# A change to a kernel

A Trainium2 kernel in raw Bass for eight cores. Each change is traced through the code before it is run; then its result is given, and at the end why.

## The inputs

From the reference program:

~~~python
kernel_name = 'mk_prb_d1_jaxref_1024_a6f9cf'
def setup_inputs(seed: int = 0):
    np.random.seed(seed)
    _w = jnp.asarray
    def _L0_attn_setup():
        import jax, jax.numpy as jnp
        import numpy as np
        D_MODEL = 1024
        N_HEADS = 16
        HEAD_DIM = D_MODEL // N_HEADS
        B, N = (4, 4096)
        EPS = 1e-06
        def _feature_map(x):
            return jnp.where(x > 0, x + 1.0, jnp.exp(x))
        key = jax.random.key(seed)
        ks = jax.random.split(key, 9)
        s = 1.0 / np.sqrt(D_MODEL)
        return {'x': jax.random.normal(ks[0], (B, N, D_MODEL), jnp.float32), 'Wq': jax.random.normal(ks[1], (D_MODEL, D_MODEL), jnp.float32) * s, 'bq': jax.random.normal(ks[2], (D_MODEL,), jnp.float32) * 0.02, 'Wk': jax.random.normal(ks[3], (D_MODEL, D_MODEL), jnp.float32) * s, 'bk': jax.random.normal(ks[4], (D_MODEL,), jnp.float32) * 0.02, 'Wv': jax.random.normal(ks[5], (D_MODEL, D_MODEL), jnp.float32) * s, 'bv': jax.random.normal(ks[6], (D_MODEL,), jnp.float32) * 0.02, 'Wo': jax.random.normal(ks[7], (D_MODEL, D_MODEL), jnp.float32) * s, 'bo': jax.random.normal(ks[8], (D_MODEL,), jnp.float32) * 0.02}
    _L0_attn_in = _L0_attn_setup()
    def _L0_ffn_setup():
        import jax, jax.numpy as jnp
        import numpy as np
        DIM = 1024
        DEPTH = 7
        PAR = 8
        N_NODES = 2 ** (DEPTH + 1) - 1
        WIDTH = PAR * N_NODES
        key = jax.random.key(seed)
        k1, k2, k3, k4 = jax.random.split(key, 4)
        init_k = float(np.sqrt(1.0 / DIM))
        init_k2 = float(np.sqrt(1.0 / ((DEPTH + 1) * PAR)))
        oldx = jax.random.normal(k1, (4, 2048, DIM), dtype=jnp.float32)
        W_in = jax.random.uniform(k2, (WIDTH, DIM), jnp.float32, -init_k, init_k)
        b_in = jax.random.uniform(k3, (WIDTH,), jnp.float32, -init_k, init_k)
        W_out = jax.random.uniform(k4, (DIM, WIDTH), jnp.float32, -init_k2, init_k2)
        return {'oldx': oldx, 'W_in': W_in, 'b_in': b_in, 'W_out': W_out}
    _L0_ffn_in = _L0_ffn_setup()
    _d = {
        "L0_attn_x": _L0_attn_in["x"],
        "L0_attn_Wq": _L0_attn_in["Wq"],
        "L0_attn_bq": _L0_attn_in["bq"],
        "L0_attn_Wk": _L0_attn_in["Wk"],
        "L0_attn_bk": _L0_attn_in["bk"],
        "L0_attn_Wv": _L0_attn_in["Wv"],
        "L0_attn_bv": _L0_attn_in["bv"],
        "L0_attn_Wo": _L0_attn_in["Wo"],
        "L0_attn_bo": _L0_attn_in["bo"],
        "L0_ffn_W_in": _L0_ffn_in["W_in"],
        "L0_ffn_b_in": _L0_ffn_in["b_in"],
        "L0_ffn_W_out": _L0_ffn_in["W_out"],
    }
    _x0 = _d["L0_attn_x"]
    _d["L0_attn_x"] = jax.random.normal(jax.random.fold_in(jax.random.key(seed), 1), (16, 2048, 1024), dtype=_x0.dtype)
    del _x0
    return _d
~~~

## The kernel

This version passes the check below.

~~~python
import numpy as np
import ml_dtypes
import concourse.bass as bass
import concourse.mybir as mybir
from concourse.bass_utils import run_bass_kernel_spmd
F32 = mybir.dt.float32
BF16 = mybir.dt.bfloat16
AF = mybir.ActivationFunctionType
ALU = mybir.AluOpType
NCORES = 8
D = 1024
SEQ = 2048
TPB = 16
NB = 2
NT = TPB * NB
NG = 4
GROUPS = NB * NG
NH = 16
PAR = 8
NNODES = 255
NF = 4
TD = 6
EPS_LN = 1e-5
EPS_AT = 1e-6
SET_LN = "natural_log_exp_and_others"
SET_SILU = "silu_and_others"
def _chunk_col(tree, node):
    if node < 15:
        return 0, 15 * tree + node
    bits = []
    while node > 30:
        bits.append(node % 2 == 0)
        node = (node - 1) // 2
    chunk = 1
    for right in reversed(bits):
        chunk = 2 * chunk + int(right)
    return chunk, 16 * tree + node - 15
def _path_tables():
    path = np.zeros((128, 256), dtype=np.float32)
    thr = np.full((128, 2), -0.5, dtype=np.float32)
    for tree in range(PAR):
        for node in range(31):
            chunk, col = _chunk_col(tree, node)
            n = node
            rights = 0
            while n > 0:
                up = (n - 1) // 2
                right = n == 2 * up + 2
                path[_chunk_col(tree, up)[1], 128 * chunk + col] = 1.0 if right else -1.0
                rights += int(right)
                n = up
            thr[col, chunk] = rights - 0.5
    return path, thr
def ring_table():
    order = []
    take = order.append
    for g in range(GROUPS):
        for pr in range(4):
            if g == 1 and pr == 2:
                take(("bd", g, 0))
            take(("q", g, pr))
        for p in range(PAR):
            take(("l", g, p))
            if g == NG:
                take(("m", g, p))
        for i in range(4):
            take(("o", g, i))
    return {key: ((2 + k) % 3, order[k - 3] if k >= 3 else None) for k, key in enumerate(order)}
def build_nc():
    nc = bass.Bass("TRN2", target_bir_lowering=False)
    def din(name, shape):
        return nc.dram_tensor(name, shape, F32, kind="ExternalInput").ap()
    x_d = din("x", [NT * 128, D])
    y_d = nc.dram_tensor("y", [NT * 128, D], F32, kind="ExternalOutput").ap()
    wq_d = din("wqt", [D, D])
    wk_d = din("wkt", [D, D])
    wv_d = din("wvt", [D, D])
    wo_d = din("wot", [D, D])
    win_d = din("wint", [D, 2048])
    wout_d = din("woutt", [2048, D])
    bk_d = din("bk", [1, D])
    bv_d = din("bv", [2, 512])
    bcol_d = din("bcol", [128, 24])
    nrm_d = nc.dram_tensor("nrm", [128, 512], F32, kind="Internal").ap()
    path_np, thr_np = _path_tables()
    ident_d = nc.inline_tensor(np.eye(128, dtype=ml_dtypes.bfloat16), name="identc").ap()
    path_d = nc.inline_tensor(path_np.astype(ml_dtypes.bfloat16), name="pathc").ap()
    thr_d = nc.inline_tensor(thr_np, name="thrc").ap()
    def sb(name, cols, dt):
        return nc.alloc_sbuf_tensor(name, [128, cols], dt).ap()
    s_kvw = sb("s_kvw", 16384, BF16)
    s_wq = sb("s_wq", 8192, BF16)
    s_wo = sb("s_wo", 8192, BF16)
    s_win = sb("s_win", 16384, BF16)
    s_xnt = [sb(f"s_xnt{g}", 4096, BF16) for g in range(GROUPS)]
    s_x = [sb(f"s_x{i}", D, F32) for i in range(3)]
    s_phi = sb("s_phi", 4096, BF16)
    s_msk = sb("s_msk", 8192, BF16)
    s_xn = [sb(f"s_xn{i}", D, BF16) for i in range(2)]
    s_ident = sb("s_ident", 128, BF16)
    s_path = sb("s_path", 256, BF16)
    s_kb = [sb(f"s_kb{b}", 64, BF16) for b in range(NB)]
    s_rn3 = sb("s_rn3", 1024, F32)
    s_bv = sb("s_bv", 512, F32)
    s_thr = sb("s_thr", 2, F32)
    s_bcol = sb("s_bcol", 24, F32)
    s_bq1 = sb("s_bq1", 8, F32)
    s_nb = sb("s_nb", 16, F32)
    s_cns = sb("s_cns", 3, F32)
    s_st = [sb(f"s_st{i}", 12, F32) for i in range(2)]
    s_mv = [sb(f"s_mv{i}", 2, F32) for i in range(2)]
    s_rs = [sb(f"s_rs{i}", 2, F32) for i in range(2)]
    s_wk = s_kvw[:, 0:8192]
    s_wv = s_kvw[:, 8192:16384]
    s_wout = s_kvw
    s_bk1 = s_phi[:, 0:2048].bitcast(F32)
    s_e = s_phi[:, 2048:3072]
    s_phik = [s_msk[:, 0:1024], s_msk[:, 1024:2048]]
    s_v = [s_msk[:, 2048:3104], s_msk[:, 3104:4160]]
    s_kf = s_msk[:, 4160:6208].bitcast(F32)
    s_kvs = s_msk[:, 7152:8192].bitcast(F32)
    kvs3 = s_kvs.rearrange("p (j m) -> p j m", j=8)
    f_x = [s_wq[:, 2048 * i:2048 * (i + 1)].bitcast(F32) for i in range(NF)]
    f_kf = [s_win[:, 2048 * i:2048 * (i + 1)].bitcast(F32) for i in range(NF)]
    f_phik = [s_win[:, 8192 + 1024 * i:8192 + 1024 * (i + 1)] for i in range(NF)]
    f_xn = [s_win[:, 12288 + 1024 * i:12288 + 1024 * (i + 1)] for i in range(NF)]
    f_v = [s_wo[:, 1056 * i:1056 * (i + 1)] for i in range(NF)]
    f_e = [s_wo[:, 4224 + 1024 * i:4224 + 1024 * (i + 1)] for i in range(2)]
    s_bd = [s_phi[:, 3072:4096], s_xn[0]]
    s_tmp = [s_rn3[:, 0:512], s_msk[:, 5120:6144].bitcast(F32)]
    s_dec = s_msk[:, 1536:2048]
    s_sil = [s_xn[1], s_bv.bitcast(BF16)]
    SCALED = (2, 0, 1, 3)
    s_nrm = s_rn3[:, 0:512]
    def rn_of(g, pr):
        if g == 0:
            k = SCALED.index(pr)
            return s_kvw[:, 8192 + 2048 * k:8192 + 2048 * (k + 1)].bitcast(F32)
        if pr < 2:
            return s_xnt[g - 1][:, 2048 * pr:2048 * (pr + 1)].bitcast(F32)
        return s_msk[:, 6144:8192].bitcast(F32) if pr == 2 else s_rn3
    pp = [nc.alloc_psum_tensor(f"p{i}", [128, 1024], F32).ap() for i in range(4)]
    ppb = [p.bitcast(BF16) for p in pp]
    def bank(i):
        return pp[i // 2][:, 512 * (i % 2):512 * (i % 2 + 1)]
    def bank_b(i):
        return ppb[i // 2][:, 1024 * (i % 2):1024 * (i % 2 + 1)]
    def heads(buf):
        return buf.rearrange("p (h j) -> p h j", h=NH)
    def x_of(t):
        return f_x[t] if t < NF else s_x[(t - NF) % 3]
    def xn_of(t):
        return f_xn[t] if t < NF else s_xn[t % 2]
    def kf_of(t):
        return f_kf[t] if t < NF else s_kf
    def e_of(t):
        return f_e[t % 2] if t < NF else s_e
    def phik_of(t):
        return f_phik[t] if t < NF else s_phik[t % 2]
    def v_of(t):
        return f_v[t] if t < NF else s_v[t % 2]
    def xnt3(t):
        return s_xnt[t // 4].rearrange("p (c j) -> p c j", c=8)[
            :, :, 128 * (t % 4):128 * (t % 4 + 1)]
    ring = ring_table()
    def sem(name):
        return nc.semaphore(name).__enter__()
    d_xf = [sem(f"d_xf{t}") for t in range(NF)]
    d_x = [sem(f"d_x{i}") for i in range(3)]
    d_y = [sem(f"d_y{i}") for i in range(3)]
    d_xt = [sem(f"d_xt{i}") for i in range(2)]
    d_ident, d_bk, d_bv, d_cst = sem("d_ident"), sem("d_bk"), sem("d_bv"), sem("d_cst")
    d_wk = [sem(f"d_wk{c}") for c in range(8)]
    d_wv = [sem(f"d_wv{c}") for c in range(8)]
    d_wo, d_wq, d_win = sem("d_wo"), sem("d_wq"), sem("d_win")
    d_wout = [sem(f"d_wout{i}") for i in range(5)]
    d_nrm = sem("d_nrm")
    d_rn = [sem(f"d_rn{pr}") for pr in range(4)]
    v_cns, v_st, v_mv, v_xn = sem("v_cns"), sem("v_st"), sem("v_mv"), sem("v_xn")
    v_kf, v_phik, v_bk1, v_bq1 = sem("v_kf"), sem("v_phik"), sem("v_bk1"), sem("v_bq1")
    v_kb, v_tmp, v_bd, v_bdt = sem("v_kb"), sem("v_tmp"), sem("v_bd"), sem("v_bdt")
    a_ln, a_rs, a_xt, a_e = sem("a_ln"), sem("a_rs"), sem("a_xt"), sem("a_e")
    a_v, a_kvs, a_m = sem("a_v"), sem("a_kvs"), sem("a_m")
    t_xt, t_k, t_v, t_kv = sem("t_xt"), sem("t_k"), sem("t_v"), sem("t_kv")
    t_bdt, t_m = sem("t_bdt"), sem("t_m")
    g_zero = sem("g_zero")
    t_q, t_n, t_l, t_c, t_oa, t_o = (sem(n) for n in ("t_q", "t_n", "t_l", "t_c", "t_oa", "t_o"))
    a_q, a_nl, a_rn, a_silu = sem("a_q"), sem("a_nl"), sem("a_rn"), sem("a_silu")
    v_qmin, v_phi, v_qn, v_dec = sem("v_qmin"), sem("v_phi"), sem("v_qn"), sem("v_dec")
    v_on, v_rt, v_lf, v_msk, v_y = (sem(n) for n in ("v_on", "v_rt", "v_lf", "v_msk", "v_y"))
    v_nb = sem("v_nb")
    def loads_x(s):
        return 16 * ((s - NF) // 3 + 1)
    def buf_x(s):
        return (s - NF) % 3
    def stores_y(s):
        return 16 * (1 + sum(1 for r in range(NT, s) if buf_x(r) == buf_x(s)))
    def chunk_of(c):
        return s_msk[:, 512 * c:512 * (c + 1)]
    LOADS_WO = 16 * 8
    def xt_ready(eng, t):
        if t < TD:
            eng.wait_ge(a_xt, t + 1)
        else:
            eng.wait_ge(d_xt[t % 2], 16 * ((t - TD) // 2 + 1))
    def prog_sync():
        Y = nc.sync
        for t in range(NF):
            Y.dma_start(out=f_x[t], in_=x_d[128 * t:128 * (t + 1), :]).then_inc(d_xf[t], 16)
        def load_x(s):
            t = s % NT
            Y.dma_start(out=s_x[buf_x(s)], in_=x_d[128 * t:128 * (t + 1), :]).then_inc(
                d_x[buf_x(s)], 16)
        Y.wait_ge(d_wk[3], 16)
        Y.dma_start(out=s_bk1, in_=bass.AP(tensor=bk_d.tensor, offset=bk_d.offset,
                                           ap=[[0, 128], [1, D]])).then_inc(d_bk, 16)
        Y.wait_ge(d_wk[7], 16)
        load_x(NF)
        Y.wait_ge(d_wv[3], 16)
        load_x(NF + 1)
        Y.wait_ge(d_wv[6], 16)
        load_x(NF + 2)
        Y.dma_start(out=s_path, in_=path_d).then_inc(d_cst, 16)
        Y.dma_start(out=s_thr, in_=thr_d).then_inc(d_cst, 16)
        Y.dma_start(out=s_bcol, in_=bcol_d).then_inc(d_cst, 16)
        for a in range(2):
            Y.dma_start(out=s_bv[64 * a:64 * a + 64, :],
                        in_=bass.AP(tensor=bv_d.tensor, offset=bv_d.offset + 512 * a,
                                    ap=[[0, 64], [1, 512]])).then_inc(d_bv, 16)
        for t in range(NF, NT):
            Y.wait_ge(v_xn, t + 1)
            if t >= TD:
                Y.dma_start_transpose(out=xnt3(t), in_=s_xn[t % 2]).then_inc(d_xt[t % 2], 16)
            load_x(t + 3)
        def spread_n(g):
            Y.wait_ge(a_rn, g + 1)
            Y.dma_start(out=nrm_d, in_=s_nrm).then_inc(d_nrm, 16)
            Y.wait_ge(d_nrm, 16 * (g + 1))
            for pr in SCALED:
                for a in range(2):
                    row = 64 * (pr % 2) + 2 * (pr // 2) + a
                    Y.dma_start(
                        out=rn_of(g, pr)[64 * a:64 * a + 64, :].rearrange("p (h j) -> p h j", h=2),
                        in_=bass.AP(tensor=nrm_d.tensor, offset=nrm_d.offset + 512 * row,
                                    ap=[[0, 64], [32 * 512, 2], [1, 512]])).then_inc(d_rn[pr], 16)
        for t in range(NT - 1):
            if t % 4 == 0:
                spread_n(t // 4)
            Y.wait_ge(v_y, t + 1)
            Y.dma_start(out=y_d[128 * t:128 * (t + 1), :], in_=s_x[buf_x(NT + t)]).then_inc(
                d_y[buf_x(NT + t)], 16)
            if t + 3 < NT:
                Y.wait_ge(d_y[buf_x(NT + t)], stores_y(NT + t))
                load_x(NT + t + 3)
        t = NT - 1
        for half in range(2):
            c = slice(512 * half, 512 * (half + 1))
            Y.wait_ge(v_y, NT + half)
            Y.dma_start(out=y_d[128 * t:128 * (t + 1), c],
                        in_=s_x[buf_x(NT + t)][:, c]).then_inc(d_y[buf_x(NT + t)], 16)
        for s in range(2 * NT - 3, 2 * NT):
            Y.wait_ge(d_y[buf_x(s)], stores_y(s) + (16 if s == 2 * NT - 1 else 0))
    def prog_pool():
        G = nc.gpsimd
        G.wait_ge(d_xf[0], 16)
        for s_w, w_d, ds in ((s_wk, wk_d, d_wk), (s_wv, wv_d, d_wv)):
            for c in range(8):
                G.dma_start(out=s_w[:, 1024 * c:1024 * (c + 1)],
                            in_=w_d[128 * c:128 * (c + 1), :]).then_inc(ds[c], 16)
        def load_chunk(s_w, w_d, d_w, c, cols):
            G.dma_start(out=s_w[:, cols * c:cols * (c + 1)],
                        in_=w_d[128 * c:128 * (c + 1), :]).then_inc(d_w, 16)
        def load_w(s_w, w_d, d_w, n):
            G.dma_start(out=s_w.rearrange("p (c j) -> p c j", c=n),
                        in_=w_d.rearrange("(c p) j -> p c j", p=128)).then_inc(d_w, 16)
        G.wait_ge(t_kv, NF)
        G.memset(s_kb[0], 0.0)
        G.memset(s_bd[0], 0.0).then_inc(g_zero, 1)
        n = 0
        for t in range(TD, TD + 24):
            G.wait_ge(d_xt[t % 2], 16 * ((t - TD) // 2 + 1))
            while 3 * n < 4 * (t - TD + 1):
                c = n % 8
                if n < 8:
                    load_chunk(s_wo, wo_d, d_wo, c, 1024)
                elif n < 16:
                    load_chunk(s_wq, wq_d, d_wq, c, 1024)
                else:
                    h = 1024 * (n // 8 - 2)
                    G.dma_start(out=s_win[:, 2048 * c + h:2048 * c + h + 1024],
                                in_=win_d[128 * c:128 * (c + 1), h:h + 1024]).then_inc(d_win, 16)
                n += 1
        G.wait_ge(t_v, NT)
        load_w(s_wout[:, 0:8192], wout_d[0:1024, :], d_wout[0], 8)
        G.wait_ge(v_bd, 1)
        G.wait_ge(d_xt[0], 16 * (NT - TD) // 2)
        G.memset(s_kb[1], 0.0)
        G.memset(s_bd[1], 0.0).then_inc(g_zero, 1)
        for k in range(4):
            G.wait_ge(v_qn, k + 1)
            load_w(s_wout[:, 8192 + 2048 * k:8192 + 2048 * (k + 1)],
                   wout_d[1024 + 256 * k:1024 + 256 * (k + 1), :], d_wout[1 + k], 2)
        G.wait_ge(t_oa, 4 * NG)
        for c in range(8):
            load_chunk(s_wo, wo_d, d_wo, c, 1024)
    def prog_act():
        S = nc.scalar
        S.dma_start(out=s_ident, in_=ident_d).then_inc(d_ident, 16)
        S.preload_act_table_set(SET_LN)
        S.wait_ge(v_cns, 1)
        def rstd(t):
            k = t % 2
            S.wait_ge(v_mv, t + 1)
            S.activation(s_rs[k][:, 0:1], s_mv[k][:, 1:2], AF.Ln,
                         bias=s_cns[:, 0:1]).then_inc(a_ln, 1)
            S.wait_ge(a_ln, t + 1)
            S.activation(s_rs[k][:, 1:2], s_rs[k][:, 0:1], AF.Exp, scale=-0.5).then_inc(a_rs, 1)
        def copy_xt(t, bk):
            S.wait_ge(t_xt, t + 1)
            S.copy(xnt3(t), bank_b(bk).rearrange("p (c j) -> p c j", c=8)).then_inc(a_xt, 1)
        def exp_k(t):
            S.wait_ge(v_kf, t + 1)
            done = t - 1 if t < NF else t
            if done > 0:
                S.wait_ge(v_phik, done)
            S.activation(e_of(t), kf_of(t), AF.Exp, bias=s_cns[:, 2:3]).then_inc(a_e, 1)
        def copy_v(t, slot):
            S.wait_ge(t_v, t + 1)
            if t >= NF + 2:
                S.wait_ge(t_kv, t - 1)
            S.copy(heads(v_of(t))[:, :, 0:64],
                   pp[slot].rearrange("p (h j) -> p h j", h=NH)).then_inc(a_v, 1)
        def save_kv(b):
            S.wait_ge(t_kv, TPB * (b + 1))
            if b > 0:
                S.wait_ge(v_bd, b)
            src = pp[3].rearrange("p (b r) -> p b r", b=2)[:, :, 0:264].rearrange(
                "p b (j m) -> p b j m", j=4)[:, :, :, 0:65]
            S.copy(s_kvs.rearrange("p (b j m) -> p b j m", b=2, j=4), src).then_inc(a_kvs, 1)
        def copy_m(n, j, half, bk):
            S.wait_ge(t_m, n + 1)
            S.copy(s_wo[:, 1024 * j + 512 * half:1024 * j + 512 * (half + 1)],
                   bank(bk)).then_inc(a_m, 1)
        for t in range(NF):
            rstd(t)
            if t > 0:
                copy_xt(t - 1, 2 * (t - 1))
        copy_xt(NF - 1, 2 * (NF - 1))
        for t in range(NF):
            exp_k(t)
        rstd(NF)
        for t in range(NF):
            copy_v(t, t)
            if t == 2:
                copy_xt(NF, 0)
        rstd(NF + 1)
        for t in range(NF, NT):
            if t == TPB:
                save_kv(0)
            if t + 1 < TD:
                copy_xt(t + 1, 4)
            exp_k(t)
            r = t - TPB - 4
            if 0 <= r < 8:
                copy_m(2 * r, r, 0, 5)
            if t + 2 < NT:
                rstd(t + 2)
            copy_v(t, 1)
            if 0 <= r < 8:
                copy_m(2 * r + 1, r, 1, 5)
        def exp_q(g, pr):
            slot = ring["q", g, pr][0]
            for h in range(2):
                j = 2 * pr + h
                S.wait_ge(t_q, 8 * g + j + 1)
                if g == 0 and j == 0:
                    S.wait_ge(v_phik, NT)
                S.activation(s_phi[:, 512 * j:512 * (j + 1)], pp[slot][:, 512 * h:512 * (h + 1)],
                             AF.Exp, bias=s_bcol[:, j:j + 1]).then_inc(a_q, 1)
        def recip_n(g):
            S.wait_ge(t_n, g + 1)
            S.activation(s_nrm, bank(6), AF.Ln, bias=s_cns[:, 1:2]).then_inc(a_nl, 1)
            S.wait_ge(a_nl, g + 1)
            S.activation(s_nrm, s_nrm, AF.Exp, scale=-1.0).then_inc(a_rn, 1)
        def silu(g, p):
            slot = ring["l", g, p][0]
            k = 8 * g + p
            if k >= 2:
                S.wait_ge(v_msk, k - 1)
            for ab in range(2):
                c = 2 * p + ab
                if c == 0:
                    S.wait_ge(v_dec, g + 1)
                else:
                    S.wait_ge(t_l, 16 * g + c + 1)
                S.activation(s_sil[p % 2][:, 512 * ab:512 * (ab + 1)],
                             pp[slot][:, 512 * ab:512 * (ab + 1)], AF.Silu,
                             bias=s_bcol[:, 8 + c:9 + c]).then_inc(a_silu, 1)
        for g in range(GROUPS):
            exp_q(g, 0)
            if g == 0:
                save_kv(1)
            for pr in range(1, 4):
                exp_q(g, pr)
            recip_n(g)
            S.preload_act_table_set(SET_SILU)
            for p in range(PAR):
                if g == 0 and p == 0:
                    S.wait_ge(d_xt[1], 16 * (NT - TD) // 2)
                if g == 0 and p == 1:
                    S.wait_ge(v_bd, 2)
                silu(g, p)
                if g == NG:
                    slot = ring["m", g, p][0]
                    for half in range(2):
                        S.wait_ge(t_m, 16 + 2 * p + half + 1)
                        S.copy(s_wo[:, 1024 * p + 512 * half:1024 * p + 512 * (half + 1)],
                               bank(2 * slot + half)).then_inc(a_m, 1)
            if g < GROUPS - 1:
                S.preload_act_table_set(SET_LN)
    def prog_vec():
        V = nc.vector
        V.memset(s_cns[:, 0:1], EPS_LN)
        V.memset(s_cns[:, 1:2], 1e-18)
        V.memset(s_cns[:, 2:3], -1.0)
        for buf in f_v + s_v[:1]:
            V.memset(heads(buf)[:, :, 64:65], 1.0)
        V.memset(heads(s_v[1])[:, :, 64:65], 1.0).then_inc(v_cns, 1)
        def ln_stats(t):
            k, x = t % 2, x_of(t)
            if t < NF:
                V.wait_ge(d_xf[t], 16)
            else:
                V.wait_ge(d_x[buf_x(t)], loads_x(t))
            V.bn_stats(s_st[k][:, 0:6], x[:, 0:512])
            V.bn_stats(s_st[k][:, 6:12], x[:, 512:1024]).then_inc(v_st, 1)
            V.wait_ge(v_st, t + 1)
            if t >= 2:
                V.wait_ge(a_rs, t - 1)
            V.bn_aggr(s_mv[k], s_st[k]).then_inc(v_mv, 1)
        def ln_apply(t):
            k = t % 2
            V.wait_ge(a_rs, t + 1)
            if NF + 2 <= t < TD + 2:
                V.wait_ge(t_xt, t - 1)
            elif t >= TD + 2:
                V.wait_ge(d_xt[k], 16 * ((t - TD) // 2))
            V.tensor_scalar(xn_of(t), x_of(t), s_mv[k][:, 0:1], s_rs[k][:, 1:2],
                            ALU.subtract, ALU.mult).then_inc(v_xn, 1)
        def add_bk(t, slot):
            V.wait_ge(t_k, t + 1)
            if t > NF:
                V.wait_ge(v_phik, t)
            V.tensor_tensor(kf_of(t), pp[slot], s_bk1, ALU.add).then_inc(v_kf, 1)
        def max_k(t):
            V.wait_ge(a_e, t + 1)
            if t >= NF + 2:
                V.wait_ge(t_kv, t - 1)
            V.scalar_tensor_tensor(phik_of(t), e_of(t), 1.0, kf_of(t),
                                   ALU.min, ALU.max).then_inc(v_phik, 1)
        def build_kb(b):
            kb3 = s_kb[b].rearrange("p (j f) -> p j f", f=4)
            V.wait_ge(a_kvs, b + 1)
            V.wait_ge(g_zero, b + 1)
            for a in range(2):
                p = slice(64 * a, 64 * a + 64)
                V.tensor_copy(kb3[p, 0:4, a:a + 1], kvs3[p, 0:4, 64:65])
                i = V.tensor_copy(kb3[p, 4:8, 2 + a:3 + a], kvs3[p, 4:8, 64:65])
            i.then_inc(v_kb, 1)
        def build_bd(b):
            bd3 = s_bd[b].rearrange("p (j f) -> p j f", j=8)
            tmp = s_tmp[b].rearrange("p (j m) -> p j m", j=8)
            V.tensor_tensor(tmp, s_bv.rearrange("p (j m) -> p j m", j=8),
                            kvs3[:, :, 64:65].broadcast_to([128, 8, 64]),
                            ALU.mult).then_inc(v_tmp, 1)
            V.wait_ge(v_tmp, b + 1)
            V.tensor_tensor(bd3[0:64, :, 0:64], tmp[0:64], kvs3[0:64, :, 0:64], ALU.add)
            V.tensor_tensor(bd3[64:128, :, 64:128], tmp[64:128], kvs3[64:128, :, 0:64],
                            ALU.add).then_inc(v_bd, 1)
        for t in range(NF):
            ln_stats(t)
            ln_apply(t)
        V.wait_ge(d_bk, 16)
        V.tensor_scalar(s_bk1, s_bk1, 1.0, None, ALU.add).then_inc(v_bk1, 1)
        V.wait_ge(v_bk1, 1)
        for t in range(NF):
            add_bk(t, t)
        for t in range(NF):
            max_k(t)
        for t in (NF, NF + 1):
            ln_stats(t)
            ln_apply(t)
        for t in range(NF, NT):
            add_bk(t, 0)
            if t + 2 < NT:
                ln_stats(t + 2)
            max_k(t)
            if t + 2 < NT:
                ln_apply(t + 2)
            if t == TPB:
                V.wait_ge(d_cst, 48)
                V.tensor_scalar(s_bq1, s_bcol[:, 0:8], 1.0, None, ALU.add).then_inc(v_bq1, 1)
                V.tensor_scalar(s_nb, s_bcol[:, 8:24], -1.0, None, ALU.mult).then_inc(v_nb, 1)
                V.wait_ge(v_nb, 1)
            if t == TPB + 1:
                build_kb(0)
            if t == TPB + 2:
                V.wait_ge(d_bv, 32)
                build_bd(0)
            if t == TPB + 3:
                V.wait_ge(t_bdt, 1)
                V.tensor_copy(s_bd[0], bank_b(5)).then_inc(v_bdt, 1)
        def phi_q(g, pr):
            slot = ring["q", g, pr][0]
            for h in range(2):
                j = 2 * pr + h
                k = 8 * g + j + 1
                pt, ph = pp[slot][:, 512 * h:512 * (h + 1)], s_phi[:, 512 * j:512 * (j + 1)]
                V.wait_ge(a_q, k)
                V.tensor_scalar(ph, ph, 1.0, None, ALU.min).then_inc(v_qmin, 1)
                V.wait_ge(v_qmin, k)
                V.scalar_tensor_tensor(ph, pt, s_bq1[:, j:j + 1], ph, ALU.add,
                                       ALU.max).then_inc(v_phi, 1)
        def scale_phi(g, pr):
            rn, ph = rn_of(g, pr), s_phi[:, 1024 * pr:1024 * (pr + 1)]
            V.wait_ge(d_rn[pr], 32 * (g + 1))
            V.scalar_tensor_tensor(ph, rn, 1.0 / EPS_AT, ph, ALU.min,
                                   ALU.mult).then_inc(v_qn, 1)
        def dec(g):
            slot = ring["l", g, 0][0]
            V.wait_ge(t_l, 16 * g + 1)
            V.tensor_scalar(s_dec, pp[slot][:, 0:512], s_bcol[:, 8:9],
                            0.0, ALU.add, ALU.is_gt).then_inc(v_dec, 1)
        def top(g, c):
            V.wait_ge(t_c, 2 * g + 2 - c)
            V.tensor_scalar(chunk_of(c), pp[3][:, 512 * c:512 * (c + 1)], s_thr[:, c:c + 1], None,
                            ALU.is_ge).then_inc(v_on, 1)
        def right(g, c):
            slot = ring["l", g, c // 2][0]
            V.wait_ge(a_silu, 16 * g + c + 1)
            if c == 1:
                V.wait_ge(v_on, 2 * g + 1)
                V.wait_ge(t_c, 2 * g + 2)
            elif c % 2 == 0:
                V.wait_ge(v_lf, 7 * g + c // 2)
                if c == 6 and g > 0:
                    V.wait_ge(v_qn, 4 * g + 1)
            V.scalar_tensor_tensor(chunk_of(2 * c + 1), pp[slot][:, 512 * (c % 2):512 * (c % 2 + 1)],
                                   s_nb[:, c:c + 1], chunk_of(c), ALU.is_gt,
                                   ALU.mult).then_inc(v_rt, 1)
        def left(g, c):
            V.wait_ge(v_rt, 7 * g + c)
            V.tensor_tensor(chunk_of(2 * c), chunk_of(c), chunk_of(2 * c + 1),
                            ALU.subtract).then_inc(v_lf, 1)
        def mask(g, p):
            k = 8 * g + p
            V.wait_ge(a_silu, 16 * g + 2 * p + 2)
            if p == 0:
                V.wait_ge(v_on, 2 * g + 2)
            V.wait_ge(v_lf, 7 * g + min(2 * p + 1, 7))
            if p == 0:
                m = s_msk[0:127, 0:512]
                V.tensor_tensor(m, m, s_sil[0][0:127, 0:512], ALU.mult)
                m = s_msk[:, 512:1024]
                V.tensor_tensor(m, m, s_sil[0][:, 512:1024], ALU.mult).then_inc(v_msk, 1)
            else:
                m = s_msk[:, 1024 * p:1024 * (p + 1)]
                V.tensor_tensor(m, m, s_sil[p % 2], ALU.mult).then_inc(v_msk, 1)
        def add_y(t, slot):
            s = NT + t
            V.wait_ge(t_o, t + 1)
            V.wait_ge(d_x[buf_x(s)], loads_x(s))
            V.tensor_tensor(s_x[buf_x(s)], pp[slot], s_x[buf_x(s)], ALU.add).then_inc(v_y, 1)
        for g in range(GROUPS):
            phi_q(g, 0)
            phi_q(g, 1)
            if g == 1:
                slot = ring["bd", g, 0][0]
                V.wait_ge(t_bdt, 2)
                V.tensor_copy(s_bd[1], bank_b(2 * slot)).then_inc(v_bdt, 1)
            phi_q(g, 2)
            phi_q(g, 3)
            dec(g)
            if g == 0:
                build_kb(1)
                build_bd(1)
            top(g, 1)
            right(g, 1)
            left(g, 1)
            top(g, 0)
            mask(g, 0)
            for p in range(1, 4):
                if p == 3:
                    scale_phi(g, 2)
                    if g == 0:
                        scale_phi(g, 0)
                for c in (2 * p, 2 * p + 1):
                    right(g, c)
                if g == 0 and p == 3:
                    scale_phi(g, 1)
                    scale_phi(g, 3)
                for c in (2 * p, 2 * p + 1):
                    left(g, c)
                mask(g, p)
            for p, pr in ((4, 0), (5, 1), (6, 3)):
                if g > 0:
                    scale_phi(g, pr)
                mask(g, p)
            mask(g, 7)
            for i_ in range(4):
                t = 4 * g + i_
                slot = ring["o", g, i_][0]
                if t < NT - 1:
                    add_y(t, slot)
            if g == GROUPS - 1:
                x = s_x[buf_x(2 * NT - 1)]
                V.wait_ge(d_x[buf_x(2 * NT - 1)], loads_x(2 * NT - 1))
                for half in range(2):
                    c = slice(512 * half, 512 * (half + 1))
                    V.wait_ge(t_o, NT + half)
                    V.tensor_tensor(x[:, c], pp[slot][:, c], x[:, c], ALU.add).then_inc(v_y, 1)
    def prog_pe():
        T = nc.tensor
        def transpose_xn(t, bk):
            T.wait_ge(v_xn, t + 1)
            pb, xn = bank_b(bk), xn_of(t)
            for c in range(8):
                i = T.transpose(pb[:, 128 * c:128 * (c + 1)], xn[:, 128 * c:128 * (c + 1)],
                                s_ident)
            i.then_inc(t_xt, 1)
        def proj(t, slot, s_w, chunks):
            g, q = t // 4, t % 4
            for c in chunks:
                for half in range(2):
                    i = T.matmul(pp[slot][:, 512 * half:512 * (half + 1)],
                                 s_xnt[g][:, 512 * c + 128 * q:512 * c + 128 * (q + 1)],
                                 s_w[:, 1024 * c + 512 * half:1024 * c + 512 * (half + 1)],
                                 start=(c == 0), stop=(c == 7))
            return i
        def kv(t):
            first, last = t % TPB == 0, t % TPB == TPB - 1
            phik, v = phik_of(t), heads(v_of(t))
            T.wait_ge(v_phik, t + 1)
            T.wait_ge(a_v, t + 1)
            if t == 0:
                T.wait_ge(a_v, NF)
            if t == TPB:
                T.wait_ge(a_kvs, 1)
            for h in range(NH):
                a, j = h % 2, h // 2
                c0 = 512 * (j // 4) + 66 * (j % 4)
                i = T.matmul(pp[3][64 * a:64 * a + 64, c0:c0 + 65], phik[:, 64 * h:64 * h + 64],
                             v[:, h, 0:65], start=(first and j % 4 == 0),
                             stop=(last and j % 4 == 3), tile_position=(0, 64 * a))
            i.then_inc(t_kv, 1)
        def transpose_bd(b, bk):
            T.wait_ge(v_bd, b + 1)
            pb = bank_b(bk)
            for j in range(8):
                i = T.transpose(pb[:, 128 * j:128 * (j + 1)], s_bd[b][:, 128 * j:128 * (j + 1)],
                                s_ident)
            i.then_inc(t_bdt, 1)
        def make_m(b, j, half, bk):
            T.matmul(bank(bk), s_bd[b][:, 128 * j:128 * (j + 1)],
                     s_wo[:, 1024 * j + 512 * half:1024 * j + 512 * (half + 1)],
                     start=True, stop=True).then_inc(t_m, 1)
        def first(s_w, d_w, c, tiles):
            T.wait_ge(d_w[c], 16)
            for t in tiles:
                i = proj(t, t, s_w, (c,))
            return i
        def warm(n):
            for _ in range(n):
                T.transpose(bank_b(7)[:, 0:128], s_ident, s_ident)
        T.wait_ge(d_ident, 16)
        warm(36)
        transpose_xn(0, 0)
        warm(8)
        T.wait_ge(a_xt, 1)
        first(s_wk, d_wk, 0, (0,))
        transpose_xn(1, 2)
        first(s_wk, d_wk, 1, (0,))
        T.wait_ge(a_xt, 2)
        for c in (0, 1):
            first(s_wk, d_wk, c, (1,))
        transpose_xn(2, 4)
        first(s_wk, d_wk, 2, (0, 1))
        T.wait_ge(a_xt, 3)
        for c in (0, 1, 2):
            first(s_wk, d_wk, c, (2,))
        transpose_xn(3, 6)
        first(s_wk, d_wk, 3, (0, 1, 2))
        T.wait_ge(a_xt, 4)
        for c in range(4):
            first(s_wk, d_wk, c, (3,))
        for c in range(4, 7):
            first(s_wk, d_wk, c, range(NF))
        for t in range(NF):
            first(s_wk, d_wk, 7, (t,)).then_inc(t_k, 1)
        for t in (0, 1):
            T.wait_ge(v_kf, t + 1)
            for c in (0, 1):
                first(s_wv, d_wv, c, (t,))
        first(s_wv, d_wv, 2, (0, 1))
        T.wait_ge(v_kf, 3)
        for c in (0, 1, 2):
            first(s_wv, d_wv, c, (2,))
        first(s_wv, d_wv, 3, (0, 1, 2))
        T.wait_ge(v_kf, 4)
        for c in range(4):
            first(s_wv, d_wv, c, (3,))
        for c in (4, 5):
            first(s_wv, d_wv, c, range(NF))
        for t in range(NF):
            first(s_wv, d_wv, 6, (t,))
            first(s_wv, d_wv, 7, (t,)).then_inc(t_v, 1)
            if t == 2:
                T.wait_ge(a_v, 1)
                transpose_xn(NF, 0)
        for t in range(NF, NT):
            xt_ready(T, t)
            if t > NF:
                T.wait_ge(v_kf, t)
            proj(t, 0, s_wk, range(8)).then_inc(t_k, 1)
            for r in (range(NF) if t == NF else [t - 1]):
                kv(r)
            if t + 1 < TD:
                T.wait_ge(a_v, NF)
                if t > NF:
                    T.wait_ge(a_xt, t + 1)
                transpose_xn(t + 1, 4)
            r = t - TPB - 4
            if 0 <= r < 8:
                if r == 0:
                    T.wait_ge(v_bdt, 1)
                    T.wait_ge(d_wo, LOADS_WO)
                else:
                    T.wait_ge(a_m, 2 * r)
                make_m(0, r, 0, 5)
            T.wait_ge(a_v, t)
            proj(t, 1, s_wv, range(8)).then_inc(t_v, 1)
            if 0 <= r < 8:
                T.wait_ge(a_m, 2 * r + 1)
                make_m(0, r, 1, 5)
            if t == TPB + 3:
                T.wait_ge(a_v, NF)
                transpose_bd(0, 5)
        def slot_free(key):
            slot, before = ring[key]
            if before is None:
                T.wait_ge((v_kf, a_v, a_m)[slot], (NT, NT, 16)[slot])
                return slot
            kind, g, n = before
            if kind == "q":
                T.wait_ge(v_phi, 8 * g + 2 * n + 2)
            elif kind == "l":
                if n < 4:
                    T.wait_ge(v_rt, 7 * g + 2 * n + 1)
                else:
                    T.wait_ge(a_silu, 16 * g + 2 * n + 2)
            elif kind == "m":
                T.wait_ge(a_m, 16 + 2 * n + 2)
            elif kind == "bd":
                T.wait_ge(v_bdt, 2)
            else:
                T.wait_ge(v_y, 4 * g + n + 1)
            return slot
        def q_pair(g, pr):
            slot = slot_free(("q", g, pr))
            for h in range(2):
                j = 2 * pr + h
                for c in range(8):
                    i = T.matmul(pp[slot][:, 512 * h:512 * (h + 1)],
                                 s_wq[:, 1024 * c + 128 * j:1024 * c + 128 * (j + 1)],
                                 s_xnt[g][:, 512 * c:512 * (c + 1)],
                                 start=(c == 0), stop=(c == 7))
                i.then_inc(t_q, 1)
        def norm(g):
            b = g // NG
            if g > 0:
                T.wait_ge(v_on, 2 * g)
            else:
                T.wait_ge(a_kvs, 2)
            if g % NG == 0:
                T.wait_ge(v_kb, b + 1)
            T.wait_ge(v_phi, 8 * g + 8)
            for j in range(8):
                q = j % 4
                i = T.matmul(pp[3][32 * q:32 * q + 32, 0:512], s_kb[b][:, 4 * j:4 * j + 32],
                             s_phi[:, 512 * j:512 * (j + 1)], start=(j < 4), stop=(j >= 4),
                             tile_position=(0, 32 * q))
            i.then_inc(t_n, 1)
        def logits(g, p):
            slot = slot_free(("l", g, p))
            for ab in range(2):
                c0 = 256 * p + 128 * ab
                for c in range(8):
                    i = T.matmul(pp[slot][:, 512 * ab:512 * (ab + 1)],
                                 s_win[:, 2048 * c + c0:2048 * c + c0 + 128],
                                 s_xnt[g][:, 512 * c:512 * (c + 1)],
                                 start=(c == 0), stop=(c == 7))
                i.then_inc(t_l, 1)
        def counts(g):
            T.wait_ge(a_nl, g + 1)
            T.wait_ge(v_dec, g + 1)
            for c in (1, 0):
                T.matmul(pp[3][:, 512 * c:512 * (c + 1)], s_path[:, 128 * c:128 * (c + 1)], s_dec,
                         start=True, stop=True).then_inc(t_c, 1)
        def out_attn(g, i_, slot, halves):
            for j in range(8):
                if i_ == 0:
                    if j % 2 == 0:
                        T.wait_ge(v_qn, 4 * g + SCALED.index(j // 2) + 1)
                    if g % NG == 0:
                        T.wait_ge(a_m, 16 * (g // NG) + 2 * j + 2)
                for half in halves:
                    i = T.matmul(pp[slot][:, 512 * half:512 * (half + 1)],
                                 s_phi[:, 512 * j + 128 * i_:512 * j + 128 * (i_ + 1)],
                                 s_wo[:, 1024 * j + 512 * half:1024 * j + 512 * (half + 1)],
                                 start=(j == 0), stop=False)
            return i
        def out_ffn(g, i_, slot, halves):
            for n in range(16):
                if g == 0 and i_ == 0 and n >= 8 and n % 2 == 0:
                    T.wait_ge(d_wout[n // 2 - 3], 16)
                if i_ == 0 and n % 2 == 0:
                    T.wait_ge(v_msk, 8 * g + n // 2 + 1)
                for half in halves:
                    i = T.matmul(pp[slot][:, 512 * half:512 * (half + 1)],
                                 s_msk[:, 512 * n + 128 * i_:512 * n + 128 * (i_ + 1)],
                                 s_wout[:, 1024 * n + 512 * half:1024 * n + 512 * (half + 1)],
                                 start=False, stop=(n == 15))
            return i
        for g in range(GROUPS):
            b = g // NG
            if g == 0:
                T.wait_ge(d_wq, 16 * 8)
            if g == NG:
                xt_ready(T, NT - 1)
                xt_ready(T, NT - 2)
            q_pair(g, 0)
            if g == 0:
                kv(NT - 1)
            q_pair(g, 1)
            if g == 1:
                transpose_bd(1, 2 * slot_free(("bd", g, 0)))
            q_pair(g, 2)
            q_pair(g, 3)
            if g == 0:
                T.wait_ge(d_win, 16 * 16)
            logits(g, 0)
            norm(g)
            for p in range(PAR):
                if p > 0:
                    logits(g, p)
                if p == 1:
                    counts(g)
                if g == NG:
                    slot = slot_free(("m", g, p))
                    if p == 0:
                        T.wait_ge(v_bdt, 2)
                        T.wait_ge(d_wo, 2 * LOADS_WO)
                    for half in range(2):
                        make_m(1, p, half, 2 * slot + half)
            for i_ in range(4):
                slot = slot_free(("o", g, i_))
                if 4 * g + i_ < NT - 1:
                    out_attn(g, i_, slot, (0, 1)).then_inc(t_oa, 1)
                    if g == 0 and i_ == 0:
                        T.wait_ge(d_wout[0], 16)
                    out_ffn(g, i_, slot, (0, 1)).then_inc(t_o, 1)
                else:
                    for half in range(2):
                        out_attn(g, i_, slot, (half,))
                        out_ffn(g, i_, slot, (half,)).then_inc(t_o, 1)
    prog_sync()
    prog_pool()
    prog_act()
    prog_vec()
    prog_pe()
    return nc
def _prepare(inputs):
    f = {k: np.asarray(v, dtype=np.float32) for k, v in inputs.items()}
    x = f["L0_attn_x"]
    win, bin_, wout = f["L0_ffn_W_in"], f["L0_ffn_b_in"], f["L0_ffn_W_out"]
    wint = np.zeros((D, 16, 128), dtype=np.float32)
    woutt = np.zeros((16, 128, D), dtype=np.float32)
    bcol = np.zeros((128, 24), dtype=np.float32)
    bcol[:, 0:8] = f["L0_attn_bq"].reshape(8, 128).T
    for tree in range(PAR):
        for node in range(NNODES):
            chunk, col = _chunk_col(tree, node)
            row = tree * NNODES + node
            wint[:, chunk, col] = win[row]
            woutt[chunk, col] = wout[:, row]
            bcol[col, 8 + chunk] = bin_[row]
    woutt[0, 127] = f["L0_attn_bo"]
    shared = {
        "wqt": np.ascontiguousarray(f["L0_attn_Wq"].T),
        "wkt": np.ascontiguousarray(f["L0_attn_Wk"].T),
        "wvt": np.ascontiguousarray(f["L0_attn_Wv"].T),
        "wot": np.ascontiguousarray(f["L0_attn_Wo"].T),
        "wint": wint.reshape(D, 2048),
        "woutt": woutt.reshape(2048, D),
        "bk": f["L0_attn_bk"][None, :],
        "bv": np.ascontiguousarray(
            f["L0_attn_bv"].reshape(8, 2, 64).transpose(1, 0, 2)).reshape(2, 512),
        "bcol": bcol,
    }
    return [{"x": np.ascontiguousarray(x[NB * c:NB * c + NB].reshape(NT * 128, D)), **shared}
            for c in range(NCORES)]
def kernel(**inputs):
    in_maps = _prepare(inputs)
    nc = build_nc()
    res = run_bass_kernel_spmd(nc, in_maps, core_ids=list(range(NCORES)))
    outs = [np.asarray(r["y"]).reshape(2, SEQ, D) for r in res.results]
    return np.concatenate(outs, axis=0)
~~~

## The check

Each version is built for the chip and then run in the instruction-level simulator with its race detector on. The run must end, and the outputs must be finite and agree with the reference within bounds. A version can fail by a data race, a semaphore race, a deadlock, NaN or inf, wrong values, a read of memory that it has not written, or a refusal by the build. The simulator fills memory that was never written with NaN and refuses most reads of bytes that still belong to an earlier tile. The race detector takes semaphore waits and drains, with what follows from them, as order. Queue order serves between TensorE's matmuls and transposes, except in the row-tile case below; on another engine it does not order a compute instruction's write after an earlier compute instruction's read, whatever the distance. It also counts as data races, when nothing orders them, two engines on one PSUM bank and 32-partition quadrant, reads included; two matmuls from different row tiles of one tiling mode into one bank and quadrant; and two Pool instructions in which different Q7 cores both read or both write the same 16 partitions, the cores being counted from each operand's start partition. A wait on an engine's compute instruction covers its earlier compute instructions. Most reads of SBUF or PSUM bytes last written under another tensor's name are refused, padding included.

## Change 1, to the kernel above

~~~diff
--- before.py
+++ after.py
@@ -19,7 +19,7 @@
 PAR = 8
 NNODES = 255
 NF = 4
-TD = 6
+TD = 4
 EPS_LN = 1e-5
 EPS_AT = 1e-6
 SET_LN = "natural_log_exp_and_others"
@@ -351,14 +351,10 @@
         rstd(NF)
         for t in range(NF):
             copy_v(t, t)
-            if t == 2:
-                copy_xt(NF, 0)
         rstd(NF + 1)
         for t in range(NF, NT):
             if t == TPB:
                 save_kv(0)
-            if t + 1 < TD:
-                copy_xt(t + 1, 4)
             exp_k(t)
             r = t - TPB - 4
             if 0 <= r < 8:
@@ -441,9 +437,7 @@
         def ln_apply(t):
             k = t % 2
             V.wait_ge(a_rs, t + 1)
-            if NF + 2 <= t < TD + 2:
-                V.wait_ge(t_xt, t - 1)
-            elif t >= TD + 2:
+            if t >= TD + 2:
                 V.wait_ge(d_xt[k], 16 * ((t - TD) // 2))
             V.tensor_scalar(xn_of(t), x_of(t), s_mv[k][:, 0:1], s_rs[k][:, 1:2],
                             ALU.subtract, ALU.mult).then_inc(v_xn, 1)
@@ -714,21 +708,15 @@
         for t in range(NF):
             first(s_wv, d_wv, 6, (t,))
             first(s_wv, d_wv, 7, (t,)).then_inc(t_v, 1)
-            if t == 2:
-                T.wait_ge(a_v, 1)
-                transpose_xn(NF, 0)
         for t in range(NF, NT):
             xt_ready(T, t)
             if t > NF:
                 T.wait_ge(v_kf, t)
+            else:
+                T.wait_ge(a_v, 1)
             proj(t, 0, s_wk, range(8)).then_inc(t_k, 1)
             for r in (range(NF) if t == NF else [t - 1]):
                 kv(r)
-            if t + 1 < TD:
-                T.wait_ge(a_v, NF)
-                if t > NF:
-                    T.wait_ge(a_xt, t + 1)
-                transpose_xn(t + 1, 4)
             r = t - TPB - 4
             if 0 <= r < 8:
                 if r == 0:
~~~

### Trace

1. Hunks in order.
 - `TD = 6` becomes 4. This moves every formula with `TD`: `xt_ready`, the SP transposes, the `d_xt` wait of `ln_apply`, the Pool pacing loop, and the closing waits on `d_xt`.
 - ACT: `copy_xt(NF, 0)` and `copy_xt(5, 4)` go (`t_xt`, `a_xt`, banks 0 and 4, `s_xnt[1]`).
 - VectorE: `ln_apply` loses the wait on `t_xt` for tiles 6 and 7; the `d_xt` wait now starts at `t >= 6`.
 - PE: `transpose_xn(4, 0)` and its `a_v` wait go; a `T.wait_ge(a_v, 1)` is added before `proj(4, 0, s_wk, ...)`.
 - PE: `transpose_xn(5, 4)` and its wait on `a_v` go, and with them the `a_xt` wait under `if t > NF`, which t=4 did not take.

2. Who now writes `xnt3(4)` and `xnt3(5)`? SP runs `for t in range(NF, NT)`: wait `v_xn >= t + 1`, then `if t >= TD` the DMA transpose. At t=4 it waits for 5 and reads `s_xn[0]` into `s_xnt[1]` columns 0:128 of each chunk, raising `d_xt[0]` by 16. At t=5 it waits for 6, reads `s_xn[1]` and raises `d_xt[1]`. `xn_of(4)` is `s_xn[0]` and `xn_of(5)` is `s_xn[1]`, so the names agree. The operand is bf16 with 128 partitions, issued from SP into SBUF. Its access pattern differs from that of tile 8 only in the buffer. All transposes are on one SP stream; the Trainium skill's DMA Bandwidth & Descriptors page warns of two different transposing streams, and Pool's loads do not transpose.

3. Do the counts agree? Even tiles 4..30 give 14 transposes, 224 on `d_xt[0]`; odd tiles 5..31 give 224 on `d_xt[1]`. `xt_ready` at t=4: `16 * (0 // 2 + 1)` = 16. At t=5: `1 // 2` = 0, so 16. At t=17: 13 // 2 + 1 = 7, 112; odd tiles 5..17 are seven. At t=31: 27 // 2 + 1 = 14, 224. Pool's and ACT's `16 * (NT - TD) // 2` = 224. Every count matches.

4. Can a `d_xt` wait be met by the wrong transpose? `ln_apply(6)` waits `d_xt[0] >= 16 * (2 // 2)` = 16, so tile 4 has landed before `s_xn[0]` is rewritten. `v_xn` 7, and with it the transpose of tile 6, follows. Tile 7 waits 16 on `d_xt[1]`; tile 8 waits 32; tile 31 waits `16 * 13` = 208, thirteen odd tiles 5..29. One transpose per semaphore is in flight at a time, so each threshold has one meaning. The same wait covers the read of `s_xn` by DMA, which took the place of PE's read for tiles 4 and 5. `ln_apply(4)` and `ln_apply(5)` are the first writers of those buffers, so no wait is due there.

5. Are the `a_xt` and `t_xt` chains complete? `transpose_xn` is called for 0..3, giving `t_xt` = 4. `copy_xt` runs for 0..3, giving `a_xt` = 4. PE's remaining waits are 1..4 literally, and `xt_ready` uses `a_xt` only for t < 4, which never occurs in its calls (4..31). No wait for 5 or 6 is left.

6. PSUM slot 0 at t=4. `proj(4, 0, s_wk)` writes banks 0 and 1, which held V of tile 0. Its reader is `copy_v(0, 0)`, which raises `a_v` to 1. The `else: T.wait_ge(a_v, 1)` stands directly before the matmuls, and t=4 takes the `else` because `t > NF` is false. The earlier K reading by `add_bk(0, 0)` was ordered before V by `v_kf >= 1`. At t=5 `v_kf >= 5` covers `add_bk(4, 0)`.

7. The removed `T.wait_ge(a_v, NF)`: did it guard anything else? `kv(0)` writes `pp[3]`, and has its own `if t == 0: T.wait_ge(a_v, NF)`, after `copy_v(3, 3)`. `proj(4, 1, s_wv)` writes `pp[1]` after `T.wait_ge(a_v, t)` with t=4, later than `copy_v(1, 1)`. At t=5 it waits 5, later than `copy_v(4, 1)`. Slot 2 is next written by `transpose_bd(0, 5)` at t=19 behind `a_v >= NF`. So slots 1, 2 and 3 stay guarded.

8. Does Pool start overwriting too soon? It now paces on t=4..27. Before the loop stands `G.wait_ge(t_kv, NF)`. First load: n=0 at t=4, into `s_wo`, which holds `f_v` and `f_e`. `kv(3)` has completed by `t_kv` 4, and PE had waited `v_phik >= 4`, which is after V's reads of `f_e` and `f_kf`; V in turn waited `a_e`. `s_wq` holds `f_x`, last read by `ln_apply(3)`, earlier on V than the `v_phik` increments. `s_win` holds `f_kf`, `f_phik` and `f_xn`; the last is read by PE transposes older than `kv`. All readers are covered by that one wait, without the old gate at tile 6.

9. Does the Pool loop still issue all 32 loads? At t=4, `3n < 4` gives n=0, 1. At t=16, `3n < 52` reaches n=17. At t=27, `3n < 96` reaches n=31. So `d_wo` gets 128, `d_wq` 128 and `d_win` 256, as PE expects. The next wait, `t_v >= NT`, still covers the last reads of `s_wk` before `s_wout[:, 0:8192]` is written.

10. Deadlock? PE at t=4 needs `d_xt[0]` 16. That needs SP past `d_wv[6]` (Pool DMAs, gated only by `d_xf[0]`) and `v_xn` 5. `ln_apply(4)` needs `a_rs` 5 from `rstd(4)`, which stands in ACT after `exp_k(0..3)` and before any `copy_v`. `exp_k` needs `v_kf` from t_k 1..4, long issued. Tile 5: `rstd(5)` follows `copy_v(0..3)`, needing `t_v` 4, which PE raises before its loop. Then V reaches `add_bk(4)`, met by `t_k` 5. ACT goes `exp_k(4)`, `rstd(6)`, `copy_v(4, 1)`; V does `ln_stats(6)`, `max_k(4)`, `ln_apply(6)`, with `d_xt[0]` 16 already present. Pool's loop waits on nothing but `d_xt`. No cycle appears.

11. New neighbours on V without the `t_xt` wait: `bn_aggr(6)` rewrites `s_mv[0]` after `ln_apply(4)` read it. `V.wait_ge(v_st, 7)` waits on a later V instruction, which covers that read. `rstd(6)` rewrites `s_rs[0]` only after `v_mv` 7. Neither leaned on the removed wait.

12. Later reuse. `s_bd[1]` is `s_xn[0]`: Pool's memset follows `d_xt[0] >= 224`. `s_sil[0]` is `s_xn[1]`: ACT waits `d_xt[1] >= 224` before `silu(0, 0)`. `rn_of(2, 0)` covers `s_xnt[1]`; its tile 4 and 5 writers were awaited by PE, and SP reaches `spread_n(2)` behind `a_rn` 3 and `v_y` 8, after group 1's PE reads. Group 1's queries on PE follow PE's own `xt_ready` waits for tiles 4..7.

13. Weighing: every count matches, no starved wait was found, and each removed wait has a surviving substitute. The riskiest new access is the write of `pp[0]` by `proj(4, 0, s_wk)`, closed by `T.wait_ge(a_v, 1)`. Next is the rewrite of `s_xn[0]` by `ln_apply(6)`, closed by the `d_xt[k]` wait from `t >= TD + 2`. The forecast is a pass.

Verdict before the run: it passes the check (chance of passing: 95 in 100).

### Result

The version passed the check. It also gave the right result on a Trainium2 chip.

## Why change 1 passed

A near version failed with a data race:

~~~text
PsumBankConflict: PSUM bank conflict (core 0): PE WRITE(p0) and the earlier Activation READ(p0) both use PSUM bank 0, partitions 0-31, and nothing orders them: the earlier instruction is Activation instruction #20 and engine PE is only synchronized with Activation instructions through #19.
Prior Instruction I-500 : ACT TensorCopy out=[dt.bfloat16@s_wo_set:[[8192, 128], [66, 16], [1, 64]]] in=[dt.float32@p0_set:[[1024, 128], [1, 1024]]]  update:S[a_v]++1
[cut]
~~~

From that version to this one:

~~~diff
--- before.py
+++ after.py
@@ -713,4 +713,6 @@
             if t > NF:
                 T.wait_ge(v_kf, t)
+            else:
+                T.wait_ge(a_v, 1)
             proj(t, 0, s_wk, range(8)).then_inc(t_k, 1)
             for r in (range(NF) if t == NF else [t - 1]):
~~~

The weak spot is bank 0 between V of tile 0 and K of tile 4. `copy_v(0, 0)` on ScalarE reads `pp[0]`; `proj(4, 0, s_wk, range(8))` on TensorE then rewrites it. In the original kernel, `T.wait_ge(a_v, 1)` before `transpose_xn(NF, 0)` covered that read for this matmul too. Change 1 removes that block and sets the same wait in the `else` taken at t = 4.

The near version differs only by that `else`. Its message names a PE write of p0 against an Activation read of p0, output in `s_wo` with pattern `[66, 16], [1, 64]`: `copy_v(0, 0)` into `f_v[0]`. `xt_ready(T, 4)` proves only `v_xn` 5, hence `a_rs` 5 from `rstd(4)`, which stands just before `copy_v(0, 0)`. That fits "only synchronized with Activation instructions through #19", the read being #20; the PE instruction is not printed, likely the first matmul of `proj(4, 0, s_wk, ...)`.

The rule, from the skill page on PSUM and from the message: two engines on one bank and quadrant must be ordered by a semaphore. The chip does not arbitrate such a pair. The near version on a chip: not run.

The other removed waits have substitutes: `d_xt[k]` guards `s_xn`, and `kv(0)` keeps its own `T.wait_ge(a_v, NF)`.

The trace in hindsight. Step 6 decided it: at t = 4 the `else` waits for `a_v` 1, raised by `copy_v(0, 0)`, before slot 0 is rewritten. The near version's race confirms that no other wait covers this pair. Recounted: 14 transposes per parity give 224; tile 31 waits 208 after thirteen odd transposes; the Pool loop reaches n = 31 at t = 27, since 93 < 96. No step rested on left-out lines. The result settles the deadlock doubt of step 10, and in the simulator the reuse doubts of steps 8, 11 and 12; the chip run gave right values as well.

To carry over. When a removed PE block carried a semaphore wait, check which later PSUM write on that queue relied on it, and whether the remaining waits reach the last reader of that bank or stop one instruction short.
